# A change to a kernel

A Trainium2 kernel in raw Bass. Each change is traced through the code before it is run; then its result is given, and at the end why.

## The inputs

From the reference program:

~~~python
kernel_name = 'mk_conv_seq_d2_conv_nhwc256_r4_d6868b'
~~~

The reference program's inputs, by name, type and shape:

~~~text
x: float32 [1, 64, 64, 64]
L0_conv_sin_i: float32 [1, 64, 16]
L0_conv_cos_i: float32 [1, 64, 16]
L0_conv_sin_j: float32 [1, 64, 16]
L0_conv_cos_j: float32 [1, 64, 16]
L0_conv_gia: float32 [64]
L0_conv_bia: float32 [64]
L0_conv_gib: float32 [64]
L0_conv_bib: float32 [64]
L0_conv_Wq_i: float32 [64, 64]
L0_conv_Wkv_i: float32 [64, 128]
L0_conv_Wo_i: float32 [64, 64]
L0_conv_bo_i: float32 [64]
L0_conv_gja: float32 [64]
L0_conv_bja: float32 [64]
L0_conv_gjb: float32 [64]
L0_conv_bjb: float32 [64]
L0_conv_Wq_j: float32 [64, 64]
L0_conv_Wkv_j: float32 [64, 128]
L0_conv_Wo_j: float32 [64, 64]
L0_conv_bo_j: float32 [64]
L1_conv_ln1_w: float32 [64]
L1_conv_ln1_b: float32 [64]
L1_conv_in_proj_w: float32 [328, 64]
L1_conv_conv_w: float32 [192, 4]
L1_conv_conv_b: float32 [192]
L1_conv_dt_bias: float32 [8]
L1_conv_A_log: float32 [8]
L1_conv_D_param: float32 [8]
L1_conv_ssm_norm_w: float32 [128]
L1_conv_out_proj_w: float32 [64, 128]
L1_conv_ff_g: float32 [64]
L1_conv_ff_v: float32 [64, 64]
L1_conv_ff_b: float32 [64]
L1_conv_ln2_w: float32 [64]
L1_conv_ln2_b: float32 [64]
L1_conv_fc1_g: float32 [64]
L1_conv_fc1_v: float32 [64, 64]
L1_conv_fc1_b: float32 [64]
L1_conv_fc2_g: float32 [64]
L1_conv_fc2_v: float32 [64, 64]
L1_conv_fc2_b: float32 [64]
~~~

## The kernel

This version passes the check below. Parts that the changes do not touch are left out, as marked.

~~~python
from contextlib import ExitStack
import numpy as np
import concourse.bass as bass
from concourse import mybir
F32 = mybir.dt.float32
ALU = mybir.AluOpType
ACT = mybir.ActivationFunctionType
AX = mybir.AxisListType.X
P = 128
GRID = 64
DIM = 64
HEADS, HD = 4, 16
SSM_H, SSM_P, STATE = 8, 16, 32
INNER = SSM_H * SSM_P
LN_EPS = 1e-5
TILES = GRID // 2
CT = 8
CHUNKS = TILES // CT
CW = CT * GRID
ATT_CHUNKS = 2 * CHUNKS
PAIRS = ATT_CHUNKS * CT // 2
ATT_STEPS = 40
CONSTS = dict(ident=P, swap_sign=1, head_mask=HEADS, v_mask=P, tri=GRID, tri_quarter=GRID,
              later=P, ident2=GRID, mean_bd=P, sp_mask=2)
PARAMS = dict(wqkv_j=3 * DIM, wqkv_i=3 * DIM, cos_j=GRID, sin_j=GRID, cos_i=GRID,
              sin_i=GRID, wo_j=P, wo_i=P, w_xbc=INNER + 2 * STATE, tap_a=INNER + 2 * STATE, tap_b=INNER + 2 * STATE,
              w_dt=SSM_H, w_z=2 * P, w_out=2 * P, norm_w=2 * P, ff_vt=DIM, fc1_vt=P, fc2_vt=P,
              ff_v=DIM, fc1_v=DIM, fc2_v=DIM, conv_bx=INNER, dt_bias=SSM_H, a_log=SSM_H, d_par=SSM_H)
COLS = dict(ga_j=1, ba_j=1, gb_j=1, bb_j=1, ga_i=1, ba_i=1, gb_i=1, bb_i=1, bo_j=1, bo_i=1, ln1_w=1,
            ln1_b=1, ln2_w=1, ln2_b=1, ff_g=1, ff_b=1, fc1_g=1, fc1_b=1, fc2_g=1, fc2_b=1, conv_bbc=1)
def offsets(widths):
    at, out = 0, {}
    for name, w in widths.items():
        out[name] = (at, at + w)
        at += w
    return out, at
FOLD_STEP = 6
XT_STEP = (26, 29, 32, 35)
UT_STEP = (29, 32, 35, 38)
XP_STEP = (31, 31, 33, 33, 36, 36, 37, 37)
def attention_uses():
    steps = {-1: [("k", 0), ("q", 0), ("v", 0), ("vt0", 0), ("vt1", 0)]}
    for n in range(PAIRS):
        g, slot = divmod(n, 4)
        uses = []
        if g + 1 < ATT_CHUNKS:
            uses += [(k, g + 1) for k in (("k", "q"), ("v",), ("vt0",), ("vt1",))[slot]]
        if slot == 2 and 2 <= g < 2 + CHUNKS:
            uses.append(("yt", g - 2))
        if slot == 3 and g >= 1:
            uses.append(("wo", g - 1))
        if n == FOLD_STEP:
            uses.append(("fold", 0))
        steps[n] = uses
    for n in range(PAIRS, ATT_STEPS):
        steps[n] = []
    for n in range(ATT_STEPS):
        steps[n] += [("ut", q) for q in range(CHUNKS) if UT_STEP[q] == n]
        steps[n] += [("xt", q) for q in range(CHUNKS) if XT_STEP[q] == n]
        steps[n] += [("xp", k) for k, at in enumerate(XP_STEP) if at == n]
    steps[PAIRS + 2].append(("wo", ATT_CHUNKS - 1))
    return steps
GROUPS = ((0, 8), (8, 16), (16, 24), (24, 28), (28, 32))
SQUARE_STEP = (20, 22, 27, 31, 33)
PROJ_STEP = (22, 24, 29, 32, 34)
NORM_STEP = (25, 27, 32, 35, 37)
MLP_STEPS = ((28, 29, 30), (28, 30, 31), (37, 38, 39), (37, 38, 39), (38, 39, 40))
TAIL_STEP = 33
SSM_STEPS = 41
LAPS = 3
SOFTPLUS_STEP = 8
DT_STEP = 37
DT_PARTS = ((0, 2 * len(XP_STEP)), (2 * len(XP_STEP), TILES))
def ssm_uses():
    before = [("bc", 0), ("z0", 0), ("z1", 0)]
    steps = {m: [] for m in range(SSM_STEPS)}
    for m in range(TILES // 2 - len(XP_STEP)):
        steps[m].append(("xp", len(XP_STEP) + m))
    for c in range(1, CHUNKS):
        steps[CT * (c - 1)].append(("bc", c))
        steps[CT * (c - 1) + 4].append(("z0", c))
        steps[CT * (c - 1) + 5].append(("z1", c))
    for o in range(len(GROUPS)):
        steps[PROJ_STEP[o]] += [("ms", o), ("op", o)]
        steps[PROJ_STEP[o] + 1].append(("yo", o))
    for o in range(len(GROUPS)):
        for kind, at in zip(("f1", "f2", "fo"), MLP_STEPS[o]):
            steps[at].append((kind, o))
        steps[NORM_STEP[o]].append(("ht", o))
    return before, steps
def build(nc, x, consts, params, cols, out):
    co, n_consts = offsets(CONSTS)
# ... lines 93 to 102 left out
    turned = nc.dram_tensor("attention_j_turned", (GRID, GRID, DIM), F32, kind="Internal").ap()
    turned_w = turned.rearrange("i (u t j) c -> t i u (j c)", t=2, j=2)
    turned_r = turned.rearrange("(u t i) j c -> t i j u c", t=2, i=2)
    with ExitStack() as ctx:
        def sb(name, shape, where=ctx):
            return where.enter_context(nc.sbuf_tensor(name, shape, F32))
        def sem(name):
            return ctx.enter_context(nc.semaphore(name))
        bank = [ctx.enter_context(nc.psum_tensor(f"bank{b}", [P, CW], F32)) for b in range(8)]
        RING, SCORE, PT, OZ = bank[0:2], bank[2:4], bank[4:6], bank[6:8]
        DEC, YT = (bank[2], bank[3], bank[7]), bank[4:6]
        GB = (bank[6][:, 0:4 * GRID], bank[6][:, 4 * GRID:8 * GRID])
        def bank_of(r):
            tail = (RING[tail_at % 2], RING[(tail_at + 1) % 2]) + DEC
            return RING[r % 2] if r < tail_at else tail[(r - tail_at) % len(tail)]
        c_sb = sb("c_sb", [P, n_consts])
        p_sb = sb("p_sb", [P, n_params])
        l_sb = sb("l_sb", [P, n_cols])
        def cst(name):
            return c_sb[:, co[name][0]:co[name][1]]
        def par(name):
            return p_sb[:, po[name][0]:po[name][1]]
        def col(name, a=0, b=P):
            return l_sb[a:b, lo[name][0]:lo[name][1]]
# ... lines 127 to 157 left out
        q_bd = sb("q_bd", [P, 2, CT, 2, GRID], att)
        k_bd = sb("k_bd", [P, 2, HEADS, CW], att)
        v_bd = sb("v_bd", [P, 2, CT, P], att)
        s_max = sb("s_max", [P, 2, 8], att)
# ... lines 162 to 169 left out
        rot_cos = sb("rot_cos", [P, 2, CW], att)
        rot_sin = sb("rot_sin", [P, 2, CW], att)
        rot_swap = sb("rot_swap", [P, 2, CW], att)
        k_rot = sb("k_rot", [P, CW], att)
        v_dup = sb("v_dup", [P, CT, 2, GRID], att)
# ... lines 175 to 226 left out
        xn_ready = sem("xn_ready")
        ln_sum = sem("ln_sum")
        ln_negmean = sem("ln_negmean")
        ln_centred = sem("ln_centred")
        ln_squared = sem("ln_squared")
        ln_var = sem("ln_var")
        ln_log = sem("ln_log")
        ln_rstd = sem("ln_rstd")
        ln_done = sem("ln_done")
        ln_turned = sem("ln_turned")
        ring_filled = sem("ring_filled")
        rotated = sem("rotated")
        swapped = sem("swapped")
        q_ready = sem("q_ready")
        k_added = sem("k_added")
        k_ready = sem("k_ready")
        v_duped = sem("v_duped")
        v_ready = sem("v_ready")
        scored = sem("scored")
        s_maxed = sem("s_maxed")
        s_centred = sem("s_centred")
        exped = sem("exped")
        p_turned = sem("p_turned")
        p_copied = sem("p_copied")
        av_done = sem("av_done")
# ... lines 252 to 304 left out
        def filled(eng, use):
            r = ring_at[use]
            eng.wait_ge(ring_filled, r + 1)
            return bank_of(r)
        def drained(eng, use):
            kind, g = use
            signal, count = {
                "v": (v_duped, g + 1), "k": (rotated, 4 * g + 2), "q": (rotated, 4 * g + 4), "vt0": (v_ready, 2 * g + 1),
                "vt1": (v_ready, 2 * g + 2), "wo": (wo_biased, g + 1), "yt": (y_turned, g + 1),
                "xt": (x1_ready, g + 1), "ut": (u2_ready, g + 1), "bc": (bc_biased, g + 1),
                "z0": (z_ready, 2 * g + 1), "z1": (z_ready, 2 * g + 2), "xp": (dtv_ready, g + 1),
                "ms": (rms_logged, g + 1), "op": (y_normed, g + 1), "yo": (z1_ready, g + 1),
                "ht": (h_ready, g + 1), "f1": (f1_ready, g + 1), "f2": (f2_ready, g + 1),
                "fo": (o_added, g + 1), "fold": (w_out_ready, 1)}[kind]
            eng.wait_ge(signal, count)
        def ln_tiles(m):
            if m >= 2 * CHUNKS:
                return GROUPS[m - 2 * CHUNKS]
            return CT * (m % CHUNKS), CT * (m % CHUNKS) + CT
        def x_tiles(first, end):
            return x_tok[:, first // 2:end // 2, :].rearrange("p u n -> p (u n)")
        def in_chunk(o):
            return slice(GRID * (GROUPS[o][0] % CT), GRID * (GROUPS[o][0] % CT + GROUPS[o][1] - GROUPS[o][0]))
        def side(o):
            return min(o, 1) if o != 2 else 0
        def tiled(ap):
            return ap.rearrange("p (t j) -> p t j", j=GRID)
        def x_of(layer, q):
            return x_tok[:, 4 * q:4 * q + 4, :].rearrange("p u n -> p (u n)")
        def groups(ap):
            return ap.rearrange("p (a c) -> p a c", c=DIM)
        def xn_cols(d, c, sp):
            if d == 0:
                flat = xn_t[:, :, :, :].rearrange("p t s (k r) -> p (t s) k r", r=2)
                return flat[:, :, CT * c:CT * c + CT, sp].rearrange("p i k -> p k i")
            return xn_t[:, CT * c:CT * c + CT, sp, :]
        def wide(ap, n=CT):
            return ap.unsqueeze(1).broadcast_to([ap.shape[0], n, ap.shape[1]])
        def deep(ap, n):
            return ap.unsqueeze(2).broadcast_to([ap.shape[0], ap.shape[1], n])
        HALVES = [(tau, ip) for tau in range(2) for ip in range(2)]
        def part_of(tile, q, tau, ip):
            return tile[64 * tau:64 * tau + 64, 4 * q:4 * q + 4, DIM * ip:DIM * ip + DIM]
        def store(eng, o, tau):
            first, end = GROUPS[o]
            for ip in range(2):
                eng.dma_start(out_v[tau, ip, :, first // 2:end // 2],
                              x_tok[64 * tau:64 * tau + 64, first // 2:end // 2, DIM * ip:DIM * ip + DIM]).then_inc(out_done, 16)
        @block.sync
        def _(sp):
            for q in range(CHUNKS):
                for tau, ip in HALVES:
                    sp.dma_start(part_of(x_tok, q, tau, ip), x_v[tau, ip, :, 4 * q:4 * q + 4]).then_inc(x_in[q], 16)
                if q == 1:
                    sp.dma_start(c_sb[:, :], consts).then_inc(consts_in, 16)
            sp.dma_start(l_sb[:, :], cols).then_inc(cols_in, 16)
            late = po["w_xbc"][0]
            sp.dma_start(p_sb[:, :late], params[:, :late]).then_inc(params_in, 16)
            sp.dma_start(p_sb[:, late:], params[:, late:]).then_inc(late_in, 16)
            def swap(g):
                sp.wait_ge(rotated, 4 * g + 4)
                if g >= 1:
                    sp.wait_ge(k_added, g)
                    sp.wait_ge(q_ready, 2 * g)
                for odd in range(2):
                    sp.dma_start(rot_swap[odd:P:2, :, :], rot_sin[1 - odd:P:2, :, :]).then_inc(swapped, 16)
            for g in range(CHUNKS - 1):
                swap(g)
            for g in range(CHUNKS):
                swap(CHUNKS - 1 + g)
                sp.wait_ge(y_turned, g + 1)
                for tau in range(2):
                    sp.dma_start(turned_w[tau, :, 4 * g:4 * g + 4],
                                 y_tok[64 * tau:64 * tau + 64, g, :].rearrange("p (u n) -> p u n", u=4)).then_inc(turned_out, 16)
            sp.wait_ge(turned_out, 32 * CHUNKS)
            for q in range(CHUNKS):
                if q == 1:
                    swap(ATT_CHUNKS - 1)
                for tau, ip in HALVES:
                    sp.dma_start(part_of(back, q, tau, ip), turned_r[tau, ip, :, 4 * q:4 * q + 4]).then_inc(back_in[q], 16)
            sp.wait_ge(u_starts, 3)
            for q in range(CHUNKS):
                sp.wait_ge(u2_ready, q + 1)
                for dst, half, shift in ((ut_a, 1, 1), (ut_b, 0, 2), (ut_b, 1, 3)):
                    for m in range(2):
                        src = u2[64 * m:64 * m + 64, q, :].rearrange("p (t j) -> p t j", j=GRID)
                        sp.dma_start(dst[64 * half:64 * half + 64, CT * q:CT * q + CT, m, shift:GRID],
                                     src[:, :, 0:GRID - shift]).then_inc(ut_in[q], 16)
            for o in range(len(GROUPS)):
                sp.wait_ge(o_added, o + 1)
                store(sp, o, 0)
                if o < CHUNKS - 2:
                    store(sp, o, 1)
            sp.wait_ge(out_done, 64 * len(GROUPS))
        @block.tensor
        def _(pe):
            def mm(dst, lhsT, rhs, start=True, stop=True):
                return pe.matmul(dst, lhsT, rhs, start=start, stop=stop, skip_group_check=True)
            pe.wait_ge(consts_in, 16)
            def turn(dst, src, n=4):
                for k in range(n):
                    last = pe.transpose(dst[:, P * k:P * k + P], src[:, P * k:P * k + P], cst("ident"))
                return last
# ... lines 408 to 415 left out
            def take(use):
                r = ring_at[use]
                tail = 2 + len(DEC)
                if r >= tail_at + tail:
                    drained(pe, order[r - tail])
                elif r >= tail_at + 2:
                    pe.wait_ge(dec_exped, TILES)
                elif r >= 2:
                    drained(pe, order[r - 2])
                return bank_of(r)
            def att_use(use):
                kind, g = use
                if kind in ("xt", "ut", "xp"):
                    ssm_use(use)
                    return
                dst = take(use)
                d, c = divmod(g, CHUNKS)
                if kind in ("q", "k", "v"):
                    at = DIM * ("q", "k", "v").index(kind)
                    for m in range(2):
                        last = mm(dst[64 * m:64 * m + 64, :], w_att[d][:, at:at + DIM], xn_cols(d, c, m))
                elif kind in ("vt0", "vt1"):
                    if kind == "vt0":
                        pe.wait_ge(v_duped, g + 1)
                    half = int(kind[2])
                    last = turn(dst, v_dup[:, 4 * half:4 * half + 4, :, :].rearrange("p t r j -> p (t r j)"))
                elif kind == "wo":
                    pe.wait_ge(o_ready, 4 * g + 4)
                    last = mm(dst[:, :], par("wo_j" if d == 0 else "wo_i"),
                              o_t[:, g % 2, :, :].rearrange("p t j -> p (t j)"))
                elif kind == "yt":
                    pe.wait_ge(y_ready, g + 1)
                    last = turn(dst, y_t[:, 0, g, :])
                elif kind == "fold":
                    pe.wait_ge(out_scaled, 1)
                    for hh in range(2):
                        last = mm(dst[:, DIM * hh:DIM * hh + DIM], w_ops[:, P * hh:P * hh + P], par("ff_vt"))
                last.then_inc(ring_filled, 1)
            def ssm_use(use):
# ... lines 455 to 484 left out
                elif kind == "ms":
                    w = in_chunk(c)
                    if c < CHUNKS - 1:
                        pe.wait_ge(squares_added, c + 1)
                    else:
                        pe.wait_ge(y_squared, c + 1)
                    for hh in range(1 if c < CHUNKS - 1 else 2):
                        last = mm(dst[:, 0:w.stop - w.start], cst("mean_bd"), y_sq[:, hh, w], start=hh == 0,
                                  stop=c < CHUNKS - 1 or hh == 1)
                elif kind == "op":
                    w = in_chunk(c)
# ... lines 496 to 522 left out
            for n in range(ATT_STEPS):
                if n < PAIRS:
                    g, slot = divmod(n, 4)
                    if slot == 0:
                        pe.wait_ge(q_ready, 2 * g + 2)
                        pe.wait_ge(k_ready, 4 * g + 4)
                    if n >= 2:
# ... lines 530 to 571 left out
            for m in range(SSM_STEPS):
# ... lines 573 to 579 left out
                if 0 <= e < TILES:
# ... lines 581 to 588 left out
                    for hh in range(2):
                        at = P * (e % 4) + GRID * hh
                        for term in range(2):
                            for h4 in range(4):
                                h = 4 * hh + h4
                                xs = (dtx, x_bd)[term][:, k % 2, e % 4, h, :, :].rearrange("p s n -> p (s n)")
                                rhs = d_ident[:, h, :] if term else mix[:, e % LAPS, h, :]
                                last = mm(YT[k % 2][32 * h4:32 * h4 + 32, at:at + GRID], xs, rhs,
                                          start=term == 0, stop=term == 1)
                    last.then_inc(y_summed, 1)
                if m < TILES and m % 4 == 0:
                    k, c = m // 4, m // CT
                    if m % CT == 0:
# ... lines 602 to 614 left out
        def wait_ln_turned(eng, m):
            if m < CHUNKS:
                eng.wait_ge(ln_turned, m + 1)
            elif m < 2 * CHUNKS:
                filled(eng, ("ut", m - CHUNKS))
            else:
                filled(eng, ("ht", m - 2 * CHUNKS))
        def ln_shape(m):
            n = ln_tiles(m)[1] - ln_tiles(m)[0]
            return n, GRID * n
        def ln_vector_a(v, m):
            src = x_tiles(*ln_tiles(m))
            n, w = ln_shape(m)
            v.tensor_reduce(ln_s[:, m, 0:n], groups(src), AX, ALU.add).then_inc(ln_sum, 1)
            v.wait_ge(ln_sum, m + 1)
            v.tensor_scalar(ln_n[:, m, 0:n], ln_s[:, m, 0:n], -1.0 / DIM, None, ALU.mult).then_inc(ln_negmean, 1)
            v.wait_ge(ln_negmean, m + 1)
            v.tensor_tensor(groups(cen[:, m % 2, 0:w]), groups(src), deep(ln_n[:, m, 0:n], DIM), ALU.add).then_inc(ln_centred, 1)
        def ln_scalar_a(a, m):
            n, w = ln_shape(m)
            a.wait_ge(ln_centred, m + 1)
            if m >= 2:
                a.wait_ge(ln_var, m - 1)
            a.activation(sqr[:, m % 2, 0:w], cen[:, m % 2, 0:w], ACT.Square).then_inc(ln_squared, 1)
        def ln_vector_b(v, m):
            n, w = ln_shape(m)
            v.wait_ge(ln_squared, m + 1)
            v.tensor_reduce(ln_v[:, m, 0:n], groups(sqr[:, m % 2, 0:w]), AX, ALU.add).then_inc(ln_var, 1)
        def ln_scalar_b(a, m):
            n, w = ln_shape(m)
            a.wait_ge(ln_var, m + 1)
            a.activation(ln_l[:, m, 0:n], ln_v[:, m, 0:n], ACT.Ln, bias=eps_col[:, 0:1], scale=1.0 / DIM).then_inc(ln_log, 1)
            a.wait_ge(ln_log, m + 1)
            a.activation(ln_r[:, m, 0:n], ln_l[:, m, 0:n], ACT.Exp, scale=-0.5).then_inc(ln_rstd, 1)
        def ln_vector_c(v, m):
            n, w = ln_shape(m)
            v.wait_ge(ln_rstd, m + 1)
            if m >= 2:
                wait_ln_turned(v, m - 2)
            v.tensor_tensor(groups(xhat[:, m % 2, 0:w]), groups(cen[:, m % 2, 0:w]), deep(ln_r[:, m, 0:n], DIM), ALU.mult)\
                .then_inc(ln_done, 1)
        @block.vector
        def _(v):
# ... lines 658 to 673 left out
            def late_weights():
                v.wait_ge(late_in, 16)
                v.wait_ge(cols_in, 16)
                v.tensor_tensor(w_ops[:, :], par("w_out"), par("norm_w"), ALU.mult).then_inc(out_scaled, 1)
                for k, n in enumerate(("ff", "fc1", "fc2")):
                    v.tensor_tensor(nrm_q[:, k, :], par(f"{n}_v"), par(f"{n}_v"), ALU.mult).then_inc(nrm_sq, 1)
                v.wait_ge(nrm_sq, 3)
                v.tensor_reduce(nrm_s[:, :], nrm_q[:, :, :], AX, ALU.add).then_inc(nrm_sum, 1)
                v.tensor_scalar(d_half[:, :], par("d_par"), 0.5, None, ALU.mult).then_inc(d_ready, 1)
                v.tensor_tensor(w_xdt[:, 0:INNER], par("w_xbc")[:, 0:INNER], par("tap_a")[:, 0:INNER], ALU.mult).then_inc(taps_ready, 1)
                v.tensor_copy(w_xdt[:, INNER:INNER + SSM_H], par("w_dt")).then_inc(taps_ready, 1)
                v.tensor_tensor(w_xb[:, :], par("w_xbc")[:, 0:INNER], par("tap_b")[:, 0:INNER], ALU.mult).then_inc(taps_ready, 1)
                v.tensor_tensor(w_bca[:, :], par("w_xbc")[:, INNER:], par("tap_a")[:, INNER:], ALU.mult).then_inc(taps_ready, 1)
                v.tensor_tensor(w_bcb[:, :], par("w_xbc")[:, INNER:], par("tap_b")[:, INNER:], ALU.mult).then_inc(taps_ready, 1)
            def late_scales():
                v.wait_ge(nrm_rs, 1)
                for k, n in enumerate(("ff", "fc1", "fc2")):
                    v.tensor_tensor(nrm_g[:, k:k + 1], nrm_r[:, k:k + 1], col(f"{n}_g"), ALU.mult).then_inc(nrm_ready, 1)
                v.wait_ge(a_exped, 1)
                v.tensor_scalar(a_neg[:, :], a_exp[:, :], -1.0, None, ALU.mult).then_inc(a_ready, 1)
                v.wait_ge(d_ready, 1)
                v.tensor_tensor(d_ident[:, :, :], wide(cst("ident2"), SSM_H), deep(d_half[:, :], GRID), ALU.mult)\
                    .then_inc(d_ident_ready, 1)
            def dt_slices(part):
                cols_of = slice(SSM_H * DT_PARTS[part][0], SSM_H * DT_PARTS[part][1])
                return [dt_tmp[:, k, cols_of] for k in range(5)], [dt_fin[:, k, cols_of] for k in range(2)]
            def softplus_a(part):
                T, F = dt_slices(part)
                v.wait_ge(dtv_ready, DT_PARTS[part][1] // 2)
                v.scalar_tensor_tensor(T[1], T[0], -1.0, T[0], ALU.mult, ALU.max).then_inc(dt_chain, 1)
            def softplus_b(part):
                T, F = dt_slices(part)
                v.wait_ge(dt_act, 3 * part + 1)
                v.tensor_scalar(F[1], F[0], 1.0, None, ALU.add).then_inc(dt_chain, 1)
                v.wait_ge(dt_chain, 6 * part + 2)
                v.scalar_tensor_tensor(T[3], F[1], -1.0, F[0], ALU.add, ALU.subtract).then_inc(dt_chain, 1)
            def softplus_c(part):
                T, F = dt_slices(part)
# ... lines 712 to 723 left out
            def xp_use(n):
                src = filled(v, ("xp", n))[:, 0:2 * (INNER + SSM_H)].rearrange("p (t w) -> p t w", t=2)
                v.wait_ge(y_turned, CHUNKS)
                v.tensor_tensor(xv[:, 2 * n:2 * n + 2, :], src[:, :, 0:INNER], wide(par("conv_bx"), 2), ALU.add).then_inc(xv_ready, 1)
                v.tensor_tensor(dt_tmp[:, 0, 2 * SSM_H * n:2 * SSM_H * (n + 1)].rearrange("p (t h) -> p t h", t=2),
                                src[:, :, INNER:INNER + SSM_H], wide(par("dt_bias"), 2), ALU.add).then_inc(dtv_ready, 1)
            def att_use(use):
                kind, g = use
                if kind in ("k", "q"):
                    slot = ("k", "q").index(kind)
                    src = filled(v, use)
                    if g >= 1:
                        if slot == 0:
                            v.wait_ge(k_added, g)
                            v.wait_ge(swapped, 32 * g)
                        else:
                            v.wait_ge(q_ready, 2 * g)
                    for dst, table in ((rot_cos, par("cos_" + "ji"[g // CHUNKS])), (rot_sin, sin_s[g // CHUNKS][:, :])):
                        v.tensor_tensor(dst[:, slot, :].rearrange("p (t j) -> p t j", j=GRID),
                                        src[:, :].rearrange("p (t j) -> p t j", j=GRID), wide(table), ALU.mult)\
                            .then_inc(rotated, 1)
                elif kind in ("vt0", "vt1"):
                    half = int(kind[2])
                    src = filled(v, use)
                    if half == 0 and g >= 2:
                        v.wait_ge(av_done, 4 * (g - 2) + 4)
                    v.tensor_tensor(v_bd[:, g % 2, 4 * half:4 * half + 4, :],
                                    src[:, :].rearrange("p (t n) -> p t n", n=P), wide(cst("v_mask"), 4), ALU.mult)\
                        .then_inc(v_ready, 1)
                elif kind == "xt":
                    src = filled(v, use)
                    v.wait_ge(x_halved, g + 1)
                    v.scalar_tensor_tensor(x_of(0, g), src[:, :], 0.5, flat_back[g], ALU.mult, ALU.add).then_inc(x1_ready, 1)
                    v.wait_ge(x1_ready, g + 1)
                    ln_vector_a(v, CHUNKS + g)
                elif kind == "xp":
                    xp_use(g)
                elif kind == "fold":
                    src = filled(v, use)
                    for hh in range(2):
                        for s in range(2):
                            last = v.tensor_scalar(w_ofd[:, hh, s, :], src[:, DIM * hh:DIM * hh + DIM],
                                                   cst("sp_mask")[:, s:s + 1], None, ALU.mult)
                    last.then_inc(w_out_ready, 1)
            for use in att_steps[-1]:
                att_use(use)
            for n in range(ATT_STEPS):
                if n == FOLD_STEP - 1:
                    late_weights()
                if n == FOLD_STEP + 1:
                    late_scales()
                g = (n - 8) // 4
                if (n % 4 == 0 and 0 <= g < ATT_CHUNKS - 1) or n == PAIRS + 3:
                    g = min(g, ATT_CHUNKS - 1) if n < PAIRS else ATT_CHUNKS - 1 - (n == PAIRS)
                    v.wait_ge(wo_biased, g + 1)
                    v.scalar_tensor_tensor(y_t[:, g // CHUNKS, g % CHUNKS, :], wo_e[:, :], 1.0, wo_b[:, :], ALU.min, ALU.add)\
                        .then_inc(y_ready, 1)
                if n < PAIRS:
                    v.wait_ge(scored, n + 1)
                    sc = SCORE[n % 2][:, :].rearrange("p (h j) -> p h j", j=GRID)
                    v.tensor_reduce(s_max[:, n % 2, :], sc, AX, ALU.max).then_inc(s_maxed, 1)
                    v.wait_ge(s_maxed, n + 1)
                    if n >= 2:
                        v.wait_ge(exped, n - 1)
                    v.tensor_tensor(s_cen[:, n % 2, :, :], sc, deep(s_max[:, n % 2, :], GRID), ALU.subtract)\
                        .then_inc(s_centred, 1)
                for use in att_steps[n][:1]:
                    att_use(use)
                e = n - 3
                if 0 <= e < PAIRS:
                    g, slot = divmod(e, 4)
                    v.wait_ge(z_inverted, e + 1)
                    if slot == 0 and g >= 2:
                        filled(v, ("wo", g - 2))
                    v.tensor_tensor(o_t[:, g % 2, 2 * slot:2 * slot + 2, :].rearrange("p t j -> p (t j)"),
                                    OZ[e % 2][:, 0:128], z_inv[:, e % 2, :], ALU.mult).then_inc(o_ready, 1)
                for use in att_steps[n][1:]:
# ... lines 801 to 806 left out
                if n == XT_STEP[0] + 1:
                    filled(v, ("vt1", ATT_CHUNKS - 1))
                    v.wait_ge(turned_out, 32 * CHUNKS)
                    v.memset(ut_a[64:128, :, :, 0:1], 0.0).then_inc(u_starts, 1)
# ... lines 811 to 818 left out
            def z_use(use):
                hh, c = int(use[0][1]), use[1]
                src = filled(v, use)
                v.wait_ge(z_tanh, 2 * c + hh + 1)
                if c >= 2:
                    v.wait_ge(gated, 2 * (c - 2) + 2)
                v.scalar_tensor_tensor(z_s[:, c % 2, hh, :, :].rearrange("p t j -> p (t j)"), z_th[:, hh, :], 1.0, src[:, :],
                                       ALU.add, ALU.mult).then_inc(z_ready, 1)
            def bc_silu(c):
                v.wait_ge(bc_tanh, c + 1)
                if c >= 2:
                    v.wait_ge(g_scored, 2 * (c - 2) + 2)
                for dst, rows, ready in ((b_s, slice(0, 64), b_ready), (c_s, slice(64, 128), c_ready)):
                    v.scalar_tensor_tensor(dst[:, c % 2, :], b_c[rows, 1, :], 1.0, b_c[rows, 0, :], ALU.add, ALU.mult)\
                        .then_inc(ready, 1)
            def x_silu(k):
                v.wait_ge(xth_ready, k + 1)
                at = xv[:, 4 * k:4 * k + 4, :].rearrange("p t n -> p (t n)")
                v.scalar_tensor_tensor(at, xth[k % 2].rearrange("p t n -> p (t n)"), 1.0, at, ALU.add, ALU.mult)\
                    .then_inc(xs_ready, 1)
# ... lines 839 to 843 left out
            for m in range(SSM_STEPS):
# ... lines 845 to 853 left out
                k, rest = divmod(m - 6, 4)
                if m == TILES + 1 or (rest == 0 and 0 <= k < TILES // 4 - 1):
                    k = TILES // 4 - 1 if m == TILES + 1 else k
                    c = k // 2
                    v.wait_ge(y_summed, 4 * k + 4)
# ... lines 859 to 891 left out
                if m == SOFTPLUS_STEP + 2:
                    softplus_c(1)
                if m % CT == 1 and m // CT + 1 < CHUNKS:
                    bc_silu(m // CT + 1)
                if m % 2 == 1 and m // 2 + 2 < TILES // 4:
                    x_silu(m // 2 + 2)
                if m < TILES and m % 4 == 0:
                    k = m // 4
                    v.wait_ge(g_scored, k + 1)
# ... lines 901 to 909 left out
        def _(a):
# ... lines 911 to 924 left out
            def late_weights():
                a.wait_ge(late_in, 16)
                a.activation(a_exp[:, :], par("a_log"), ACT.Exp).then_inc(a_exped, 1)
                a.wait_ge(nrm_sum, 1)
                a.activation(nrm_l[:, :], nrm_s[:, :], ACT.Ln).then_inc(nrm_log, 1)
                a.wait_ge(nrm_log, 1)
                a.activation(nrm_r[:, :], nrm_l[:, :], ACT.Exp, scale=-0.5).then_inc(nrm_rs, 1)
            def att_use(use):
                kind, g = use
                if kind == "v":
                    src = filled(a, use)
                    if g >= 1:
                        filled(a, ("vt1", g - 1))
                    a.activation(v_dup[:, :, :, :], src[:, :].rearrange("p (t j) -> p t j", j=GRID).unsqueeze(2)
                                 .broadcast_to([P, CT, 2, GRID]), ACT.Identity).then_inc(v_duped, 1)
                elif kind == "wo":
                    src = filled(a, use)
                    if g >= 1:
                        a.wait_ge(y_ready, g)
                    bias = col("bo_" + "ji"[g // CHUNKS])
                    a.activation(wo_e[:, :], src[:, :], ACT.Exp, bias=bias).then_inc(wo_exped, 1)
                    a.wait_ge(wo_exped, g + 1)
                    a.activation(wo_b[:, :], src[:, :], ACT.Relu, bias=bias).then_inc(wo_biased, 1)
                elif kind == "ut":
                    src = filled(a, use)
                    a.wait_ge(turned_out, 32 * CHUNKS)
                    a.activation(u2[:, g, :], src[:, :], ACT.Identity, bias=col("ln1_b"), scale=col("ln1_w")).then_inc(u2_ready, 1)
                    a.wait_ge(u2_ready, g + 1)
                    for m in range(2):
                        a.activation(ut_a[0:64, CT * g:CT * g + CT, m, :],
                                     u2[64 * m:64 * m + 64, g, :].rearrange("p (t j) -> p t j", j=GRID), ACT.Identity)\
                            .then_inc(ut_here, 1)
                elif kind == "yt":
                    src = filled(a, use)
                    a.activation(y_tok[:, g, :], src[:, :], ACT.Identity).then_inc(y_turned, 1)
            def softplus_a(part):
                cols_of = slice(SSM_H * DT_PARTS[part][0], SSM_H * DT_PARTS[part][1])
                a.preload_act_table_set("natural_log_exp_and_others")
                a.wait_ge(dt_chain, 6 * part + 1)
                a.activation(dt_fin[:, 0, cols_of], dt_tmp[:, 1, cols_of], ACT.Exp, scale=-1.0).then_inc(dt_act, 1)
            def softplus_b(part):
                cols_of = slice(SSM_H * DT_PARTS[part][0], SSM_H * DT_PARTS[part][1])
                a.wait_ge(dt_chain, 6 * part + 2)
                a.activation(dt_tmp[:, 2, cols_of], dt_fin[:, 1, cols_of], ACT.Ln).then_inc(dt_act, 1)
                a.wait_ge(dt_act, 3 * part + 2)
                a.activation(dt_tmp[:, 4, cols_of], dt_tmp[:, 2, cols_of], ACT.Exp, scale=-1.0).then_inc(dt_act, 1)
            def expand_k(g):
                a.wait_ge(k_added, g + 1)
                if g >= 2:
                    a.wait_ge(scored, 4 * (g - 2) + 4)
                for h in range(HEADS):
                    a.activation(k_bd[:, g % 2, h, :], k_rot[:, :], ACT.Identity, scale=cst("head_mask")[:, h:h + 1])\
                        .then_inc(k_ready, 1)
            a.wait_ge(consts_in, 16)
            expand_k(0)
            for use in att_steps[-1]:
                att_use(use)
            for n in range(ATT_STEPS):
                for use in att_steps[n][:1]:
                    att_use(use)
                e = n - 1
                if 0 <= e < PAIRS:
                    a.wait_ge(p_turned, e + 1)
                    if e >= 2:
                        a.wait_ge(av_done, e - 1)
                    a.activation(prob_t[:, e % 2, :, :].rearrange("p k n -> p (k n)"), PT[e % 2][:, :], ACT.Identity)\
                        .then_inc(p_copied, 1)
                if n < PAIRS:
                    a.wait_ge(s_centred, n + 1)
                    if n >= 2:
                        a.wait_ge(p_turned, n - 1)
                    a.activation(prob[:, n % 2, :, :].rearrange("p k n -> p (k n)"),
                                 s_cen[:, n % 2, :, :].rearrange("p h j -> p (h j)"), ACT.Exp).then_inc(exped, 1)
                for use in att_steps[n][1:]:
                    att_use(use)
                e = n - 2
                if 0 <= e < PAIRS:
                    a.wait_ge(av_done, e + 1)
                    a.activation(z_log[:, e % 2, :], OZ[e % 2][:, 128:256], ACT.Ln).then_inc(z_logged, 1)
                    a.wait_ge(z_logged, e + 1)
                    if e >= 2:
                        a.wait_ge(o_ready, e - 1)
                    a.activation(z_inv[:, e % 2, :], z_log[:, e % 2, :], ACT.Exp, scale=-1.0).then_inc(z_inverted, 1)
                g = n // 4 + 1
                if n % 4 == 2 and g < ATT_CHUNKS:
                    expand_k(g)
                if n == FOLD_STEP:
                    late_weights()
                if n == DT_STEP:
                    softplus_a(0)
                if n == DT_STEP + 1:
                    softplus_b(0)
                for q in range(CHUNKS):
                    if n == XT_STEP[q]:
                        ln_scalar_a(a, CHUNKS + q)
                    if n == XT_STEP[q] + 1:
                        ln_scalar_b(a, CHUNKS + q)
            def bc_use(c):
                src = filled(a, ("bc", c))
                if c >= 1:
                    a.wait_ge(c_ready, c)
                a.activation(b_c[:, 0, :], src[:, :], ACT.Identity, bias=col("conv_bbc")).then_inc(bc_biased, 1)
                a.wait_ge(bc_biased, c + 1)
                a.activation(b_c[:, 1, :], b_c[:, 0, :], ACT.Tanh, scale=0.5).then_inc(bc_tanh, 1)
            def z_use(use):
                hh, c = int(use[0][1]), use[1]
                src = filled(a, use)
                if c >= 1:
                    a.wait_ge(z_ready, 2 * (c - 1) + hh + 1)
                a.activation(z_th[:, hh, :], src[:, :], ACT.Tanh, scale=0.5).then_inc(z_tanh, 1)
            def x_tanh(k):
                a.wait_ge(xv_ready, 2 * k + 2)
                if k >= 2:
                    a.wait_ge(xs_ready, k - 1)
                a.activation(xth[k % 2], xv[:, 4 * k:4 * k + 4, :], ACT.Tanh, scale=0.5).then_inc(xth_ready, 1)
            def spread_x(k):
                a.wait_ge(xs_ready, k + 1)
                if k >= 2:
                    a.wait_ge(y_summed, 4 * (k - 2) + 4)
                for s in range(2):
                    rows = slice(64 * s, 64 * s + 64)
                    a.activation(x_bd[rows, k % 2, :, :, s, :].rearrange("p t h n -> p (t h) n"),
                                 xv[rows, 4 * k:4 * k + 4, :].rearrange("p t (h n) -> p (t h) n", h=SSM_H), ACT.Identity)\
                        .then_inc(x_bd_ready, 1)
# ... lines 1049 to 1055 left out
            for m in range(SSM_STEPS):
# ... lines 1057 to 1092 left out
                if m == 0:
                    spread_x(1)
                if m % 4 == 3 and 2 <= (m + 1) // 4 < TILES // 4:
                    spread_x((m + 1) // 4)
                if m % 2 == 0 and m // 2 + 2 < TILES // 4:
                    x_tanh(m // 2 + 2)
                if m == SOFTPLUS_STEP:
# ... lines 1100 to 1116 left out
        def _(gp):
# ... lines 1118 to 1121 left out
            gp.memset(xn_t[64:65, :, :, :], 1.0).then_inc(xn_ones, 1)
            gp.wait_ge(xn_ones, 2)
            gp.wait_ge(consts_in, 16)
            gp.wait_ge(params_in, 16)
            gp.wait_ge(cols_in, 16)
            for d, n in enumerate("ji"):
                gp.tensor_scalar(w_att[d][:, 0:DIM], par(f"wqkv_{n}")[:, 0:DIM], col(f"ga_{n}"), None, ALU.mult).then_inc(w_scaled, 1)
                gp.tensor_scalar(w_att[d][:, DIM:3 * DIM], par(f"wqkv_{n}")[:, DIM:3 * DIM], col(f"gb_{n}"), None, ALU.mult)\
                    .then_inc(w_scaled, 1)
            for d, n in enumerate("ji"):
                gp.tensor_scalar(sin_s[d][:, :], par(f"sin_{n}"), cst("swap_sign"), None, ALU.mult).then_inc(sin_signed, 1)
            def rotary(g):
                gp.wait_ge(swapped, 32 * g + 32)
                gp.wait_ge(rotated, 4 * g + 4)
                if g >= 1:
                    gp.wait_ge(q_ready, 2 * g)
                    gp.wait_ge(k_ready, 4 * g)
                gp.tensor_tensor(k_rot[:, :], rot_cos[:, 0, :], rot_swap[:, 0, :], ALU.add).then_inc(k_added, 1)
                if g >= 2:
                    gp.wait_ge(scored, 4 * (g - 2) + 4)
                gp.wait_ge(k_added, g + 1)
                for m in range(2):
                    rows = slice(64 * m, 64 * m + 64)
                    if m:
                        gp.wait_ge(q_ready, 2 * g + m)
                    gp.tensor_tensor(q_bd[rows, g % 2, :, m, :], rot_cos[rows, 1, :].rearrange("p (t j) -> p t j", j=GRID),
                                     rot_swap[rows, 1, :].rearrange("p (t j) -> p t j", j=GRID), ALU.add).then_inc(q_ready, 1)
            for g in range(ATT_CHUNKS):
                rotary(g)
            gp.wait_ge(q_ready, 2 * ATT_CHUNKS)
            for q in range(CHUNKS):
                quarter = back[:, 4 * q:4 * q + 4, :].rearrange("p u n -> p (u n)")
                gp.wait_ge(back_in[q], 64)
                gp.tensor_scalar(quarter, quarter, 0.5, -1.0, ALU.mult, ALU.add).then_inc(halved, 1)
                gp.wait_ge(halved, q + 1)
                gp.wait_ge(x_in[q], 64)
                gp.tensor_tensor(quarter, quarter, x_of(0, q), ALU.add).then_inc(x_halved, 1)
            gp.wait_ge(y_ready, ATT_CHUNKS)
            gp.memset(dtx[:, :, :, :, :, :], 0.0).then_inc(ssm_zeroed, 1)
            gp.memset(x_bd[:, :, :, :, :, :], 0.0).then_inc(ssm_zeroed, 1)
            gp.wait_ge(ssm_zeroed, 2)
            gp.wait_ge(dt_ready, 2)
            def scale_x(k, s):
                gp.wait_ge(xs_ready, k + 1)
                if k >= 2:
                    gp.wait_ge(y_summed, 4 * (k - 2) + 4)
                rows = slice(64 * s, 64 * s + 64)
                gp.tensor_tensor(dtx[rows, k % 2, :, :, s, :].rearrange("p t h n -> p (t h) n"),
                                 xv[rows, 4 * k:4 * k + 4, :].rearrange("p t (h n) -> p (t h) n", h=SSM_H),
                                 dt_fin[rows, 1, 4 * SSM_H * k:4 * SSM_H * (k + 1)].unsqueeze(2).broadcast_to([64, 4 * SSM_H, SSM_P]),
                                 ALU.mult).then_inc(dtx_ready, 1)
            before, count = ssm_zeroed, 2
            for m in range(SSM_STEPS):
                if m < TILES:
# ... lines 1176 to 1182 left out
                    before, count = a_masked, m + 1
                for k, sp in {1: ((0, 0), (0, 1))}.get(m, (((m + 1) // 4, (m + 1) % 4),) if m >= 3 and (m + 1) % 4 < 2 else ()):
                    if k < TILES // 4:
                        gp.wait_ge(before, count)
                        scale_x(k, sp)
                        before, count = dtx_ready, 2 * k + sp + 1
                if m - 2 in SQUARE_STEP[0:CHUNKS - 1]:
                    c = SQUARE_STEP.index(m - 2)
                    gp.wait_ge(before, count)
                    gp.wait_ge(y_squared, c + 1)
                    gp.tensor_tensor(y_sq[:, 0, :], y_sq[:, 0, :], y_sq[:, 1, :], ALU.add).then_inc(squares_added, 1)
                    before, count = squares_added, c + 1
def constants():
# ... lines 1196 to 1199 left out
    def put(name, value):
        c[:, co[name][0]:co[name][1]] = value
    put("ident", np.eye(P))
    put("swap_sign", np.where(row % 2 == 1, -1.0, 1.0)[:, None])
    put("head_mask", (pos[:, None] // HD) == np.arange(HEADS)[None, :])
    m = np.arange(P)
    put("v_mask", half[:, None] == (m[None, :] // HD % 2))
# ... lines 1207 to 1210 left out
    put("ident2", pos[:, None] == t[None, :])
    sp = row // SSM_P % 2
    put("mean_bd", (sp[:, None] == half[None, :]) / INNER)
    put("sp_mask", sp[:, None] == np.arange(2)[None, :])
    return c
def stack(*rows):
    a = np.concatenate(rows, axis=0)
    return np.concatenate([a, np.zeros((P - a.shape[0], a.shape[1]), a.dtype)], axis=0)
def two(w):
    z = np.zeros_like(w)
    return np.concatenate([np.concatenate([w, z], 1), np.concatenate([z, w], 1)], 0)
def pack(inp):
# ... lines 1223 to 1228 left out
    def put(name, value):
        p[:, po[name][0]:po[name][1]] = value
    def put_col(name, value):
        c[:value.shape[0], lo[name][0]] = value
    pair = np.arange(HD) ^ 1
    for d in "ji":
        wq, wkv = l0(f"Wq_{d}"), l0(f"Wkv_{d}")
        wk, wv = wkv[:, :DIM], wkv[:, DIM:]
        put(f"wqkv_{d}", stack(np.concatenate([wq, wk, wv], 1)))
        wo = l0(f"Wo_{d}").reshape(HD, HEADS, DIM).transpose(1, 0, 2).reshape(DIM, DIM)
        put(f"wo_{d}", two(wo))
        put(f"cos_{d}", np.tile(l0(f"cos_{d}")[0].T, (2 * HEADS, 1)))
        put(f"sin_{d}", np.tile(l0(f"sin_{d}")[0].T[pair], (2 * HEADS, 1)))
        for k in ("ga", "ba", "gb", "bb"):
            put_col(f"{k}_{d}", l0(k[0] + d + k[1]))
        put_col(f"bo_{d}", np.tile(l0(f"bo_{d}"), 2))
# ... lines 1245 to 1261 left out
    for n in ("ff", "fc1", "fc2"):
        put(f"{n}_v", np.concatenate([l1(f"{n}_v")] * 2, 0))
        put_col(f"{n}_g", np.tile(l1(f"{n}_g"), 2))
        put_col(f"{n}_b", np.tile(l1(f"{n}_b"), 2))
# ... lines 1266 to 1269 left out
    for n in ("ln1_w", "ln1_b", "ln2_w", "ln2_b"):
        put_col(n, np.tile(l1(n), 2))
# ... lines 1272 to 1274 left out
def kernel(**inputs):
    import concourse.bacc as bacc
    from concourse.bass_utils import run_bass_kernel_spmd
    inp = {k: np.asarray(v) for k, v in inputs.items()}
    params, cols = pack(inp)
    arrays = {"x": np.ascontiguousarray(inp["x"]), "consts": constants(), "params": params, "cols": cols}
    nc = bacc.Bacc("TRN2", target_bir_lowering=False, num_devices=1)
    aps = {n: nc.dram_tensor(n, a.shape, mybir.dt.from_np(a.dtype), kind="ExternalInput").ap() for n, a in arrays.items()}
    out = nc.dram_tensor("out", (1, GRID, GRID, DIM), F32, kind="ExternalOutput").ap()
    build(nc, out=out, **aps)
    r = run_bass_kernel_spmd(nc, [arrays], core_ids=[0])
    return r.results[0]["out"]
~~~

## The check

Each version is built for the chip and then run in the instruction-level simulator with its race detector on. The run must end, and the outputs must be finite and agree with the reference within bounds. A version can fail by a data race, a semaphore race, a deadlock, NaN or inf, wrong values, a read of memory that it has not written, or a refusal by the build. The simulator fills memory that was never written with NaN and refuses most reads of bytes that still belong to an earlier tile.

## Change 1, to the kernel above

~~~diff
--- before.py
+++ after.py
@@ -34,6 +34,7 @@
         out[name] = (at, at + w)
         at += w
     return out, at
+WO_STEP = (8, 12, 16, 20, 24, 28, 31, 34)
 FOLD_STEP = 6
 XT_STEP = (26, 29, 32, 35)
 UT_STEP = (29, 32, 35, 38)
@@ -47,18 +48,16 @@
             uses += [(k, g + 1) for k in (("k", "q"), ("v",), ("vt0",), ("vt1",))[slot]]
         if slot == 2 and 2 <= g < 2 + CHUNKS:
             uses.append(("yt", g - 2))
-        if slot == 3 and g >= 1:
-            uses.append(("wo", g - 1))
         if n == FOLD_STEP:
             uses.append(("fold", 0))
         steps[n] = uses
     for n in range(PAIRS, ATT_STEPS):
         steps[n] = []
     for n in range(ATT_STEPS):
+        steps[n] += [("wo", g) for g in range(ATT_CHUNKS) if WO_STEP[g] == n]
         steps[n] += [("ut", q) for q in range(CHUNKS) if UT_STEP[q] == n]
         steps[n] += [("xt", q) for q in range(CHUNKS) if XT_STEP[q] == n]
         steps[n] += [("xp", k) for k, at in enumerate(XP_STEP) if at == n]
-    steps[PAIRS + 2].append(("wo", ATT_CHUNKS - 1))
     return steps
 GROUPS = ((0, 8), (8, 16), (16, 24), (24, 28), (28, 32))
 SQUARE_STEP = (20, 22, 27, 31, 33)
@@ -362,12 +361,13 @@
             sp.dma_start(p_sb[:, :late], params[:, :late]).then_inc(params_in, 16)
             sp.dma_start(p_sb[:, late:], params[:, late:]).then_inc(late_in, 16)
             def swap(g):
-                sp.wait_ge(rotated, 4 * g + 4)
-                if g >= 1:
-                    sp.wait_ge(k_added, g)
-                    sp.wait_ge(q_ready, 2 * g)
-                for odd in range(2):
-                    sp.dma_start(rot_swap[odd:P:2, :, :], rot_sin[1 - odd:P:2, :, :]).then_inc(swapped, 16)
+                for kq in range(2):
+                    sp.wait_ge(rotated, 4 * g + 2 * kq + 2)
+                    if g >= 1:
+                        sp.wait_ge(k_added, g)
+                        sp.wait_ge(q_ready, 2 * g)
+                    for odd in range(2):
+                        sp.dma_start(rot_swap[odd:P:2, kq, :], rot_sin[1 - odd:P:2, kq, :]).then_inc(swapped, 16)
             for g in range(CHUNKS - 1):
                 swap(g)
             for g in range(CHUNKS):
@@ -733,9 +733,9 @@
                     slot = ("k", "q").index(kind)
                     src = filled(v, use)
                     if g >= 1:
+                        v.wait_ge(swapped, 64 * g)
                         if slot == 0:
                             v.wait_ge(k_added, g)
-                            v.wait_ge(swapped, 32 * g)
                         else:
                             v.wait_ge(q_ready, 2 * g)
                     for dst, table in ((rot_cos, par("cos_" + "ji"[g // CHUNKS])), (rot_sin, sin_s[g // CHUNKS][:, :])):
@@ -772,9 +772,8 @@
                     late_weights()
                 if n == FOLD_STEP + 1:
                     late_scales()
-                g = (n - 8) // 4
-                if (n % 4 == 0 and 0 <= g < ATT_CHUNKS - 1) or n == PAIRS + 3:
-                    g = min(g, ATT_CHUNKS - 1) if n < PAIRS else ATT_CHUNKS - 1 - (n == PAIRS)
+                if n - 1 in WO_STEP:
+                    g = WO_STEP.index(n - 1)
                     v.wait_ge(wo_biased, g + 1)
                     v.scalar_tensor_tensor(y_t[:, g // CHUNKS, g % CHUNKS, :], wo_e[:, :], 1.0, wo_b[:, :], ALU.min, ALU.add)\
                         .then_inc(y_ready, 1)
@@ -968,11 +967,11 @@
                 a.activation(dt_tmp[:, 2, cols_of], dt_fin[:, 1, cols_of], ACT.Ln).then_inc(dt_act, 1)
                 a.wait_ge(dt_act, 3 * part + 2)
                 a.activation(dt_tmp[:, 4, cols_of], dt_tmp[:, 2, cols_of], ACT.Exp, scale=-1.0).then_inc(dt_act, 1)
-            def expand_k(g):
+            def expand_k(g, heads=range(HEADS)):
                 a.wait_ge(k_added, g + 1)
                 if g >= 2:
                     a.wait_ge(scored, 4 * (g - 2) + 4)
-                for h in range(HEADS):
+                for h in heads:
                     a.activation(k_bd[:, g % 2, h, :], k_rot[:, :], ACT.Identity, scale=cst("head_mask")[:, h:h + 1])\
                         .then_inc(k_ready, 1)
             a.wait_ge(consts_in, 16)
@@ -995,6 +994,9 @@
                         a.wait_ge(p_turned, n - 1)
                     a.activation(prob[:, n % 2, :, :].rearrange("p k n -> p (k n)"),
                                  s_cen[:, n % 2, :, :].rearrange("p h j -> p (h j)"), ACT.Exp).then_inc(exped, 1)
+                g = n // 4 + 1
+                if n % 4 == 3 and g < ATT_CHUNKS:
+                    expand_k(g, range(2, 4))
                 for use in att_steps[n][1:]:
                     att_use(use)
                 e = n - 2
@@ -1007,7 +1009,7 @@
                     a.activation(z_inv[:, e % 2, :], z_log[:, e % 2, :], ACT.Exp, scale=-1.0).then_inc(z_inverted, 1)
                 g = n // 4 + 1
                 if n % 4 == 2 and g < ATT_CHUNKS:
-                    expand_k(g)
+                    expand_k(g, range(0, 2))
                 if n == FOLD_STEP:
                     late_weights()
                 if n == DT_STEP:
@@ -1131,8 +1133,8 @@
             for d, n in enumerate("ji"):
                 gp.tensor_scalar(sin_s[d][:, :], par(f"sin_{n}"), cst("swap_sign"), None, ALU.mult).then_inc(sin_signed, 1)
             def rotary(g):
-                gp.wait_ge(swapped, 32 * g + 32)
-                gp.wait_ge(rotated, 4 * g + 4)
+                gp.wait_ge(swapped, 64 * g + 32)
+                gp.wait_ge(rotated, 4 * g + 1)
                 if g >= 1:
                     gp.wait_ge(q_ready, 2 * g)
                     gp.wait_ge(k_ready, 4 * g)
@@ -1140,6 +1142,8 @@
                 if g >= 2:
                     gp.wait_ge(scored, 4 * (g - 2) + 4)
                 gp.wait_ge(k_added, g + 1)
+                gp.wait_ge(swapped, 64 * g + 64)
+                gp.wait_ge(rotated, 4 * g + 3)
                 for m in range(2):
                     rows = slice(64 * m, 64 * m + 64)
                     if m:
~~~

### Trace

**Step 1. The hunks in order.**
- `WO_STEP` is new: eight steps for the uses `("wo", g)`. It alters the ring order over `bank[0:2]`.
- `attention_uses` drops the slot-3 and `PAIRS + 2` placements and appends `wo` by `WO_STEP`.
- `swap(g)` becomes two halves, `kq` 0 and 1, with two DMAs each into `rot_swap[..., kq, :]`. `swapped` rises by 64 per g instead of 32.
- Vector `k`/`q`: both now wait for `swapped` at 64g.
- Vector `y_t`: taken at the step after each `WO_STEP` entry.
- `expand_k` takes a `heads` range: heads 2 and 3 run at n%4==3, heads 0 and 1 at n%4==2; `k_ready` and `k_bd` are touched.
- `rotary`: K add waits for `swapped` 64g+32 and `rotated` 4g+1; Q add waits for 64g+64 and 4g+3.

**Step 2. The `wo` schedule.** `("wo", g)` on the tensor engine waits for `o_ready` 4g+4, signalled at vector step n = (4g+3)+3 = 4g+6. For g=0 that is step 6, with `wo` at 8. For g=5 it is step 26, with `wo` at 28. For g=6 it is 30 against 31, and for g=7 it is 34 against 34. In the last case the vector engine has no `wo` work of its own, so it reaches the `o_t` write of e=31 without needing that bank filled.

The `o_t` guard `filled(v, ("wo", g - 2))` occurs at n=4g+3. At g=2 that is 11, after 8; at g=7 it is 31, while `wo` 5 is at 28. No cycle appears in the printed waits.

**Step 3. `y_t` and its readers.** The vector writes land at n = 9, 13, 17, 21, 25, 29, 32, 35. `yt` 0 to 3 are at 10, 14, 18, 22, each one step later. `XT_STEP` is 26, 29, 32, 35; the matching writes for chunks 4 to 7 are 25, 29, 32, 35, and the vector issues them at the head of the step, before `att_use`. The Scalar engine overwrites `wo_e` only after `a.wait_ge(y_ready, g)`. The `xt` branch of `ssm_use` and the definition of `order` are left out; the printed part holds together.

**Step 4. `expand_k` in two parts.** For g=1, heads 0 and 1 run in n=2 and heads 2 and 3 in n=3, giving `k_ready` 8 in total; the score at n=4 waits for `k_ready` 4·1+4 = 8. The next overwrite of `k_rot`, in `rotary(2)`, waits for `k_ready` 8, so both parts have read it. The `k_bd` slot reuse wait on `scored` stands in both calls. The last trip, g=7, runs at n=26 and 27, before the score at 28. Both parts are on one engine, so the count climbs in order.

**Step 5. `rotated` thresholds.** Per chunk the vector increments in the order `rot_cos` k (4g+1), `rot_sin` k (4g+2), `rot_cos` q (4g+3), `rot_sin` q (4g+4). GpSimd reads `rot_cos[:, 0]` after 4g+1 and `rot_cos[:, 1]` after 4g+3. The DMA reads `rot_sin[:, 0]` after 4g+2 and `rot_sin[:, 1]` after 4g+4. All four thresholds name the producer needed.

**Step 6. Reuse of the rotary buffers.** Is `rot_sin` overwritten while the previous swap reads it? Vector `k` and `q` of chunk g wait for `swapped` 64g, which is the full sum of all DMAs of chunks 0 to g-1, with chunk g's DMAs not yet issued when `k` waits. `rot_cos` is held by `k_added` g and `q_ready` 2g. `rot_swap` is held by those same two waits on the sync queue. These close.

**Step 7. What `swapped` at 64g+32 proves.** The sync engine runs, for g=0: wait `rotated` 2; issue DMA K-even and K-odd, each `.then_inc(swapped, 16)`; wait `rotated` 4; issue Q-even and Q-odd on the same `swapped`. GpSimd waits `gp.wait_ge(swapped, 64 * g + 32)`, i.e. 32, then reads `rot_swap[:, 0, :]`.

Could Q increments reach that 32? That needs the Q DMAs issued before the K DMAs end. Between the pairs the queue waits only for `rotated` 4g+4, `k_added` g and `q_ready` 2g. The latter two concern chunk g-1. `rotated` 4g+4 comes from the vector's `q` use, which waits for `filled`, `swapped` 64g and `q_ready` 2g; none depends on this chunk's K DMAs landing. The tensor engine's `take` waits also do not involve this chunk's `swapped`.

So all four DMAs of one chunk may be in flight at once, for a possible 64 increments, with the wait at the middle.

**Step 8. Whether queue order closes it.** The DMA page of the Trainium skill says that completion is not FIFO per issuing engine, and that each participating SDMA engine posts its own +1. It also warns that two in-flight DMAs sharing one semaphore can let an intermediate threshold pass early, on another DMA's completions. Here each DMA spans 64 partitions, split 16 ways, so a quick engine may post its Q increments while a slow one still owes K increments. With 20 K and 12 Q increments the sum is 32 and part of the K rows is unwritten.

A middle trip, g=3, has the same shape: base 192 is settled, wait 224, four DMAs possible in flight. The last, g=7: base 448, wait 480. In the old code the one wait was at 32g+32, the full sum of everything in flight, and the next swap could not be issued before `q_ready` had passed it. That property is lost here.

**Step 9. Remaining consumers.** The Q add waits for 64g+64, a full sum, and is sound. For g=0 the early read would meet unwritten `rot_swap` bytes; for later g, stale ones. Both follow from the same ambiguous wait, so they are consequences rather than separate faults.

**Step 10. Weighing.** The `wo` moves, the `expand_k` split and the `rotated` thresholds close on printed lines. The intermediate wait on `swapped` does not: the Q-half increments are unordered with the K-half wait on it, in every chunk from the first. A race detector that checks which increments can meet a wait should report this at chunk 0, ahead of any memory-level symptom. The forecast is a semaphore race on `swapped`; a data race on `rot_swap` is the nearest alternative.

Verdict before the run: it fails with a semaphore race (chance of passing: 10 in 100).

### Result

The version failed with a semaphore race.

~~~text
SemaphoreRace: Pool (I-4170) waits for semaphore $137 swapped >= 32, which can be met by SP (I-73) (incremented it to 16), SP (I-74) (incremented it to 32) and also by SP (I-76) (incremented it to 48), SP (I-77) (incremented it to 64): on hardware the wait may pass after either.
~~~

## Trying a fix

Step 7 found this fault: I-73 and I-74 are the K DMAs, I-76 and I-77 the Q DMAs, and Pool's `swapped >= 32` cannot tell them apart. Each half needs its own semaphore; that mends every chunk and keeps the Q DMAs free of a wait.

~~~diff
--- before.py
+++ after.py
@@ -237,4 +237,5 @@
         rotated = sem("rotated")
         swapped = sem("swapped")
+        swapped_q = sem("swapped_q")
         q_ready = sem("q_ready")
         k_added = sem("k_added")
@@ -368,5 +369,6 @@
                         sp.wait_ge(q_ready, 2 * g)
                     for odd in range(2):
-                        sp.dma_start(rot_swap[odd:P:2, kq, :], rot_sin[1 - odd:P:2, kq, :]).then_inc(swapped, 16)
+                        sp.dma_start(rot_swap[odd:P:2, kq, :], rot_sin[1 - odd:P:2, kq, :])\
+                            .then_inc((swapped, swapped_q)[kq], 16)
             for g in range(CHUNKS - 1):
                 swap(g)
@@ -734,5 +736,5 @@
                     src = filled(v, use)
                     if g >= 1:
-                        v.wait_ge(swapped, 64 * g)
+                        v.wait_ge((swapped, swapped_q)[slot], 32 * g)
                         if slot == 0:
                             v.wait_ge(k_added, g)
@@ -1134,5 +1136,5 @@
                 gp.tensor_scalar(sin_s[d][:, :], par(f"sin_{n}"), cst("swap_sign"), None, ALU.mult).then_inc(sin_signed, 1)
             def rotary(g):
-                gp.wait_ge(swapped, 64 * g + 32)
+                gp.wait_ge(swapped, 32 * g + 32)
                 gp.wait_ge(rotated, 4 * g + 1)
                 if g >= 1:
@@ -1143,5 +1145,5 @@
                     gp.wait_ge(scored, 4 * (g - 2) + 4)
                 gp.wait_ge(k_added, g + 1)
-                gp.wait_ge(swapped, 64 * g + 64)
+                gp.wait_ge(swapped_q, 32 * g + 32)
                 gp.wait_ge(rotated, 4 * g + 3)
                 for m in range(2):
~~~

Each semaphore now rises by 32 per chunk, and every wait asks for the full sum of its half. The next K pair follows `k_added` g+1 and the next Q pair `q_ready` 2g+2, both after Pool's waits. The vector's waits at 32g precede chunk g's DMAs and still guard each `rot_sin` half. One more semaphore is taken; the left-out ring order or an unprinted use of `swapped` could still hide a second fault, but a pass is likely. Chance of passing: 86 in 100.

The patched version passed the check.

The run confirms that the race on `swapped` is gone and that the extra semaphore fits; the patched version was not run on a chip. The patch cures the fault and gives up no part of the change. "free of a wait" is too strong: the Q DMAs still wait for `rotated` at 4g+4. They are only spared a wait for the K pair, such as `sp.wait_ge(swapped, 64 * g + 32)` before them, which would also cure it but end that overlap.

## Why change 1 failed

An increment that a wait on DMA increments did not count is safe only when it is ordered after the wait or after the increments that the wait counted. The Q increments are ordered after neither. The DMA page of the Trainium skill gives the reason on a chip: completion is not FIFO per issuing engine, so two DMAs in flight on one semaphore can pass a wait early. A chip could therefore read unlanded `rot_swap[:, 0, :]`. Before the change, Pool's one wait at 32g+32 counted both DMAs of the chunk, and `k_added` and `q_ready` held back the next pair.

The trace in hindsight. The forecast was right. Steps 7 and 8 decided it, and both hold: four DMAs in flight on one semaphore, a wait in the middle of their sum, and no queue order to close it.

Steps 2 and 3 rested partly on left-out lines (`order`, the `xt` branch). The pass of the patched version, with `WO_STEP` and the split `expand_k` kept, settles those doubts for the simulator only.

To carry over. When a DMA batch is split so that a consumer waits after the first part, check that every increment that the wait does not count is ordered after the wait, or after the increments that the wait counts. Where neither holds, give each part its own semaphore, or make the later part wait for the first before it is issued.
